# A change to a kernel

A Trainium2 kernel in raw Bass. Each change is traced through the code before it is run; then its result is given, and at the end why.

## The inputs

From the reference program:

~~~python
kernel_name = 'mk_adj_preln_d1_adj_r2_aa505f'
_drawn_inputs = setup_inputs
def setup_inputs(seed: int=0):
    np.random.seed(seed)
    _w = jnp.asarray
    def _rec_inputs():
        import jax
        import jax.numpy as jnp
        _gk = jax.random.key(seed)
        x = -0.000929 + 1 * jax.random.normal(jax.random.fold_in(_gk, 1), (8192, 128), jnp.float32)
        _w = (1.0 + jnp.arange(8192, dtype=jnp.float32)) ** (-0.5)
        _w = _w / _w.mean()
        _pij = jnp.clip(0.000488281 * _w[:, None] * _w[None, :], 0.0, 1.0)
        _a = jax.random.uniform(jax.random.fold_in(_gk, 2), (8192, 8192)) < _pij
        adj = _a.astype(jnp.int32)
        return (x, adj)
    x, adj = _rec_inputs()
    def _L0_gnn_setup():
        import jax, jax.numpy as jnp
        import numpy as np
        N = 4096
        IN = 128
        OUT = 128
        THR = 0.0001
        ALPHA = 0.2
        NEG = -1000000000.0
        key = jax.random.key(seed)
        k1, k2, k3, k4 = jax.random.split(key, 4)
        inp = jax.random.normal(k1, (N, IN), jnp.float32)
        W = jax.random.normal(k2, (IN, OUT), jnp.float32) * (1.414 * np.sqrt(2.0 / (IN + OUT)))
        a = jax.random.normal(k3, (2 * OUT, 1), jnp.float32) * (1.414 * np.sqrt(2.0 / (2 * OUT + 1)))
        adj = jax.random.randint(k4, (N, N), 0, 2, jnp.int32)
        return {'input': inp, 'W': W, 'a': a, 'adj': adj, 'M': N}
    _L0_gnn_all = _L0_gnn_setup()
    _L0_gnn_in = {k: v for k, v in _L0_gnn_all.items() if k in ('W', 'a')}
    del _L0_gnn_all
    return {'x': x, 'adj': adj, 'L0_gnn_W': _L0_gnn_in['W'], 'L0_gnn_a': _L0_gnn_in['a']}
def setup_inputs(seed=0):
    import zlib
    import numpy as np
    out = dict(_drawn_inputs(seed))
    spreads = {}
    factors = {}
    for name, (base, spread) in spreads.items():
        noise = np.random.default_rng([zlib.crc32(name.encode()), seed]).standard_normal(out[name].shape)
        drawn = base * np.exp(spread * noise) if base else spread * noise
        out[name] = jnp.asarray(drawn.astype(out[name].dtype))
    for name, factor in factors.items():
        out[name] = (out[name] * factor).astype(out[name].dtype)
    return out
~~~

## The kernel

This version passes the check below. Parts that the changes do not touch are left out, as marked.

~~~python
import concourse.bass as bass
from concourse import mybir
from contextlib import ExitStack
FP32 = mybir.dt.float32
BF16 = mybir.dt.bfloat16
I32 = mybir.dt.int32
ALU = mybir.AluOpType
ACT = mybir.ActivationFunctionType
AX = mybir.AxisListType.X
P = 128
LN_EPS = 1e-5
SLOPE = 0.2
THR = 1e-4
BIG = 1e30
VALID_ABOVE = -1e28
def gat_kernel(nc, x, adj, w, a, out):
    N, D = x.shape
    NT = N // P
    HALF = N // 2
    GT = 2
    NG = NT // GT
    NB = NG // 2
    CELLS = 1024
    PACK = N // CELLS
    BANK = 512
    SPLIT = 256
    RUN = 16
    SEGS = 4
    KEYS = 2 * SEGS * 8
    SLOTS = 32
    ROW = D + 1
    QT = 4
    NQ = NT // QT
    NX = 4
    XT = NT // NX
    DIAG = 8
    EXP_OFF = (127 + 10) * CELLS
    PEN = 1 << 20
    EXP_MASK = 0x7F800000
    table = nc.dram_tensor("table", (N, ROW), FP32, kind="Internal").ap()
    d_line = nc.dram_tensor("d_line", (N // P, P), FP32, kind="Internal").ap()
    x_t = x.rearrange("(t p) d -> p t d", p=P)
    out_t = out.rearrange("(t p) d -> p t d", p=P)
    table_t = table.rearrange("(t p) r -> p t r", p=P)
# ... lines 45 to 47 left out
    with ctx:
        def sb(name, shape, dt):
            return ctx.enter_context(nc.sbuf_tensor(name, shape, dt))
        def pb(name, shape, dt=FP32):
            return ctx.enter_context(nc.psum_tensor(name, shape, dt))
        def sem(name):
            return ctx.enter_context(nc.semaphore(name))
# ... lines 55 to 57 left out
        G = gbuf[:, :].rearrange("p (b i k r) -> p b i k r", b=2, i=GT, k=SLOTS)
        ident = sb("ident", [P, P], FP32)
# ... lines 60 to 64 left out
        V = sb("V", [P, GT, 2, KEYS], FP32)
# ... lines 66 to 76 left out
        need = sb("need", [GT, 2], I32)
        xm = sb("xm", [P, GT, SLOTS], FP32)
        e = sb("e", [P, GT, SLOTS], FP32)
        em = sb("em", [P, GT, SLOTS], FP32)
# ... lines 81 to 84 left out
        wts = sb("wts", [P, GT, SLOTS], FP32)
# ... lines 86 to 90 left out
        diag = sb("diag", [P, DIAG, P], FP32)
        x_in = sb("x_in", [P, 2, GT, D], FP32)
        h_in = sb("h_in", [P, 2, GT, ROW], FP32)
        negy = sb("negy", [P, GT, D], FP32)
        expy = sb("expy", [P, GT, D], FP32)
# ... lines 96 to 99 left out
        agg = banks[4:6]
# ... lines 101 to 123 left out
        FQ = 4
        f_adj = adj_ring[:, 0:2, :].rearrange("p h c -> p (h c)").rearrange("p (q c) -> p q c", q=FQ)
        f_z = f_adj.bitcast(FP32)
        f_e = adj_ring[:, 2:4, :].rearrange("p h c -> p (h c)").bitcast(FP32).rearrange("p (q c) -> p q c", q=FQ)
        f_d = mask_ring[:, :, :].rearrange("p r c -> p (r c)").bitcast(FP32).rearrange("p (q c) -> p q c", q=FQ)
        f_h = G[:, 0, :, :, :].rearrange("p i k r -> p (i k) r")
# ... lines 130 to 136 left out
        f_list = sb("f_list", [1, NT + 1], I32)
        f_counted = sb("f_counted", [1, 1], FP32)
        f_count = sb("f_count", [1, 1], I32)
        f_x = sb("f_x", [P, D], FP32)
        f_y = sb("f_y", [P, D], FP32)
        f_out = sb("f_out", [P, D], FP32)
        f_far = sb("f_far", [P, 1], FP32)
        f_max = sb("f_max", [P, FQ], FP32)
        f_sum = sb("f_sum", [P, FQ], FP32)
        f_signs = sb("f_signs", [P, FQ], FP32)
        f_row = sb("f_row", [P, 11], FP32)
        ident0 = sem("ident0")
        consts = sem("consts")
# ... lines 150 to 184 left out
        em_ready = sem("em_ready")
        q_ready = sem("q_ready")
        wts_ready = sem("wts_ready")
        diag_ready = sem("diag_ready")
        diag_used = sem("diag_used")
        xh_in = [sem(f"xh_in{u}") for u in range(2)]
        agg_ready = sem("agg_ready")
        negy_ready = sem("negy_ready")
        expy_ready = sem("expy_ready")
        out_ready = sem("out_ready")
        out_stored = [sem(f"out_stored{u}") for u in range(2)]
        flagT_ready = sem("flagT_ready")
        flag_col_ready = sem("flag_col_ready")
        flag_row_ready = sem("flag_row_ready")
        flags_ready = sem("flags_ready")
        f_const_in = sem("f_const_in")
        f_in = [sem(f"f_in{c}") for c in range(FQ)]
        f_x_in = sem("f_x_in")
        fchain = sem("fchain")
        f_pen_ready = sem("f_pen_ready")
        f_d_ready = sem("f_d_ready")
        f_z_ready = sem("f_z_ready")
        f_signs_ready = sem("f_signs_ready")
        f_m_ready = sem("f_m_ready")
        f_e_ready = sem("f_e_ready")
        f_y_ready = sem("f_y_ready")
# ... lines 211 to 214 left out
        f_T_ps_ready = sem("f_T_ps_ready")
# ... lines 216 to 220 left out
        f_stored = sem("f_stored")
        GATHER_STEPS = [(4, 6), (6, 7), (7, 8), (8, 9), (9, 10), (10, 12), (12, 16), (16, 24), (24, SLOTS)]
        DIAG_STEPS = [(DIAG, 12), (12, 16), (16, SLOTS)]
        NODE_STEPS = [range(NQ - 12, NQ - 6), range(NQ - 6, NQ)]
        F_CHUNKS = N // BANK
        F_CHAIN = 8
        F_BLOCK = 8
        def wait_mask(eng, g, r):
            if r == 0:
                eng.wait_ge(mask0_ready, g + 1)
            else:
                eng.wait_ge(mask_ready, 3 * g + r)
        class Order:
            def __init__(self, eng, s, base=0):
                self.eng, self.s, self.base, self.n = eng, s, base, 0
            def then(self, ins):
                ins.then_inc(self.s, 1)
                self.n += 1
            def settle(self, apart=False):
                self.eng.wait_ge(self.s, self.base + self.n)
                if apart:
                    stand_apart(self.eng)
        CONSTS = PACK + 10
        def stand_apart(eng):
            eng.sem_inc(wait_passed, 1)
        def for_flagged(eng, count, work):
            with eng.If(count > 0):
                with eng.Fori(0, NT // F_BLOCK) as jb:
                    with eng.If(count > jb * F_BLOCK):
                        with eng.Fori(0, F_BLOCK) as ji:
                            with eng.If(count > jb * F_BLOCK + ji):
                                work(jb * F_BLOCK + ji)
        block = ctx.enter_context(nc.Block())
        @block.sync
        def _(sp):
# ... lines 256 to 289 left out
            def f_tile(j):
                t = sp.value_load(f_list[0:1, bass.ds(j, 1)], min_val=0, max_val=NT - 1)
                sp.dma_start(f_x[:, :], x_t[:, t, :]).then_inc(f_x_in, 16)
                with sp.If(count > j + 1):
                    f_loads(j + 1)
                sp.wait_ge(f_out_ready, 2 * (j + 1))
                sp.dma_start(out_t[:, t, :], f_out[:, :]).then_inc(f_stored, 16)
                sp.wait_ge(f_stored, 16 * (j + 1))
                stand_apart(sp)
            body(0, True, False, False)
            with sp.Fori(1, NB - 1) as b:
                body(b, True, True, False)
            body(NB - 1, True, True, True)
            sp.wait_ge(packed_ready, 4 * NG)
            sp.wait_ge(d_stored, 16)
            sp.dma_start(mask_ring[:, :, :].rearrange("p r c -> p (r c)").bitcast(FP32),
                         d_line.rearrange("(o t) p -> o (t p)", o=1).to_broadcast([P, N])).then_inc(f_const_in, 16)
            sp.wait_ge(flags_ready, 1)
            count = sp.value_load(f_count[0:1, 0:1], min_val=0, max_val=NT)
            def f_loads(j):
                t = sp.value_load(f_list[0:1, bass.ds(j, 1)], min_val=0, max_val=NT - 1)
                for c in range(FQ):
                    if not (isinstance(j, int) and j == 0):
                        sp.wait_ge(f_signs_ready, (j - 1) * FQ + c + 1)
                        sp.wait_ge(f_e_ready, (j - 1) * FQ + c + 1)
                    sp.dma_start(f_adj[:, c, :], adj_q[:, t, c, :]).then_inc(f_in[c], 16)
            with sp.If(count > 0):
                f_loads(0)
            sp.wait_ge(agg_ready, NG - 1)
            sp.dma_start(f_h, table_t).then_inc(f_const_in, 16)
            body(NB, False, True, False)
            for u in range(2):
                sp.wait_ge(out_stored[u], 16 * NB)
            for_flagged(sp, count, lambda j: f_tile(j))
            sp.wait_ge(f_const_in, 32)
        @block.gpsimd
        def _(pool):
            pool.memset(ident[:, :], 0.0).then_inc(ident0, 1)
            pool.memset(pack_w[:, :, :], 0.0).then_inc(ident0, 1)
            pool.memset(center[:, :], -1.0 / D).then_inc(ident0, 1)
            pool.memset(eps[:, :], LN_EPS).then_inc(consts, 1)
            pool.memset(mean_w[:, :], 1.0 / D).then_inc(consts, 1)
            pool.memset(a_sb[:, 2:3], 1.0).then_inc(consts, 1)
            pool.iota(f_order[:, :], pattern=[[-1, NT]], base=NT, channel_multiplier=0,
                      allow_small_or_imprecise_dtypes=True).then_inc(consts, 1)
            pool.memset(f_far[:, :], -VALID_ABOVE).then_inc(consts, 1)
            pool.wait_ge(ident0, 3)
            pool.affine_select(out=center[:, :], in_=center[:, :], compare_op=ALU.not_equal, fill=1.0 - 1.0 / D,
                               base=0, pattern=[[-1, P]], channel_multiplier=1).then_inc(consts, 1)
            pool.affine_select(out=ident[:, :], in_=ident[:, :], compare_op=ALU.not_equal, fill=1.0, base=0,
                               pattern=[[-1, P]], channel_multiplier=1).then_inc(consts, 1)
            for k in range(PACK):
                pool.affine_select(out=pack_w[:, k, :], in_=pack_w[:, k, :], compare_op=ALU.not_equal,
                                   fill=float(CELLS << k), base=0, pattern=[[-1, P]],
                                   channel_multiplier=1).then_inc(consts, 1)
            pool.iota(cell_no[0:2, :].rearrange("p (a c) -> p a c", c=256), pattern=[[0, CELLS // 256], [1, 256]],
                      base=0, channel_multiplier=0, allow_small_or_imprecise_dtypes=True).then_inc(ident0, 1)
# ... lines 347 to 359 left out
            def emit(b, ahead, behind):
                if not ahead:
                    return
                for u in range(2):
                    g = 2 * b + u
                    pool.wait_ge(need_ready, g + 1)
                    pool.wait_ge(idx_ready, g + 1)
                    if behind:
                        pool.wait_ge(agg_ready, g - 1)
                    stand_apart(pool)
                    for i in range(GT):
                        left = pool.value_load(need[i:i + 1, u:u + 1], min_val=0, max_val=SLOTS * PEN)
                        def gather(k):
                            pool.indirect_dma_start(
                                out=G[:, u, i, k, :], out_offset=None, in_=table[:, :],
                                in_offset=bass.IndirectOffsetOnAxis(ap=idx[:, u, i, k:k + 1], axis=0),
                                bounds_check=N - 1, oob_is_err=False).then_inc(gathered[u], 16)
                        for k in range(GATHER_STEPS[0][0]):
                            gather(k)
                        for k0, k1 in GATHER_STEPS:
                            with pool.If(left < (SLOTS - k0) * PEN):
                                for k in range(k0, k1):
                                    gather(k)
                            with pool.Else():
                                pool.inc_swdge_sem([gathered[u]], [16 * (k1 - k0)])
            emit(0, True, False)
            with pool.Fori(1, NB) as b:
                emit(b, True, True)
            pool.wait_ge(flags_ready, 1)
            def f_tile(j):
                for c in range(FQ):
                    pool.wait_ge(f_in[c], 16 * (j + 1))
                    if c == 0:
                        pool.wait_ge(f_T_ps_ready, j * F_CHUNKS)
                    stand_apart(pool)
                    pool.tensor_scalar(f_e[:, c, :], f_adj[:, c, :], 0, -BIG, ALU.is_le, ALU.mult).then_inc(f_pen_ready, 1)
            count = pool.value_load(f_count[0:1, 0:1], min_val=0, max_val=NT)
            for_flagged(pool, count, f_tile)
        @block.scalar
        def _(act):
            act.wait_ge(consts, CONSTS)
            def node_step(n):
                if n < NQ:
                    act.wait_ge(xT_ps_ready, n + 1)
                    if n:
                        act.wait_ge(xc_ready, n)
                    nc.scalar.activation(xT[:, :], xT_ps[:, :], ACT.Copy).then_inc(xT_ready, 1)
                if n:
                    act.wait_ge(h_ps_ready, n)
                    nc.scalar.activation(ts[:, QT * (n - 1):QT * n, 0:D], h_ps[:, :].rearrange("p (t d) -> p t d", t=QT),
                                         ACT.Copy).then_inc(h_ready, 1)
                    if n % (NQ // NX) == 0:
                        c = n // (NQ // NX)
                        nc.scalar.activation(std[:, (c - 1) * XT:c * XT], var_ps[:, (c - 1) * XT:c * XT], ACT.Sqrt,
                                             bias=eps[:, 0:1]).then_inc(std_ready, 1)
                if n < NQ:
                    act.wait_ge(xc_ready, n + 1)
                    if n:
                        act.wait_ge(h_ps_ready, n)
                    nc.scalar.activation(sqT[:, :], xc_ps[:, :], ACT.Square).then_inc(sqT_ready, 1)
            def make_mask0(g, more):
                act.wait_ge(adj_in[0], 16 * (g + 1))
                if more:
                    act.wait_ge(packed_ready, 4 * (g - 1) + 1)
                nc.scalar.activation(mask_ring[:, 0, :], adj_ring[:, 0, :], ACT.Relu).then_inc(relu0_ready, 1)
                act.wait_ge(relu0_ready, g + 1)
                nc.scalar.activation(mask_ring[:, 0, :], mask_ring[:, 0, :], ACT.Sign).then_inc(mask0_ready, 1)
            def emit(b, ahead, behind):
                for u in range(2):
                    if ahead:
                        make_mask0(2 * b + u, behind or u)
                    if not behind:
                        for n in NODE_STEPS[u]:
                            node_step(n)
                        if u:
                            node_step(NQ)
                        continue
                    g = 2 * b + u - 2
                    act.wait_ge(em_ready, g + 1)
                    nc.scalar.activation(q[:, :, :], em[:, :, :], ACT.Exp).then_inc(q_ready, 1)
                    act.wait_ge(wts_ready, g + 1)
                    stand_apart(act)
                    for i in range(GT):
                        left = act.value_load(need[i:i + 1, u:u + 1], min_val=0, max_val=SLOTS * PEN)
                        base = (GT * g + i) * SLOTS
                        def diagonals(k0, k1):
                            for k in range(k0, k1):
                                if behind == "first" and i == 0 and u == 0 and k < DIAG:
                                    pass
                                else:
                                    act.wait_ge(diag_used, base + k - DIAG + 1)
                                nc.scalar.activation(diag[:, k % DIAG, :], ident[:, :], ACT.Copy,
                                                     scale=wts[:, i, k:k + 1]).then_inc(diag_ready, 1)
                        diagonals(0, DIAG)
                        for k0, k1 in DIAG_STEPS:
                            with act.If(left < (SLOTS - k0) * PEN):
                                diagonals(k0, k1)
                            with act.Else():
                                act.drain().then_inc(diag_ready, k1 - k0)
                    act.wait_ge(agg_ready, g + 1)
                    y = agg[u][:, 0:GT * D].rearrange("p (i d) -> p i d", i=GT)
                    nc.scalar.activation(negy[:, :, :], y, ACT.Relu, scale=-1.0).then_inc(negy_ready, 1)
                    act.wait_ge(negy_ready, g + 1)
                    if behind != "first" or u:
                        act.wait_ge(out_ready, g)
                    nc.scalar.activation(expy[:, :, :], negy[:, :, :], ACT.Exp, scale=-1.0).then_inc(expy_ready, 1)
            for n in range(NODE_STEPS[0][0]):
                node_step(n)
            emit(0, True, False)
            emit(1, True, "first")
            with act.Fori(2, NB) as b:
                emit(b, True, True)
            emit(NB, False, True)
            act.wait_ge(flags_ready, 1)
            def f_tile(j):
                t = act.value_load(f_list[0:1, bass.ds(j, 1)], min_val=0, max_val=NT - 1)
                for c in range(FQ):
                    act.wait_ge(f_d_ready, j * FQ + c + 1)
                    stand_apart(act)
                    nc.scalar.activation(f_z[:, c, :], f_e[:, c, :], ACT.Identity,
                                         bias=s_all[:, bass.ds(t, 1)]).then_inc(f_z_ready, 1)
                act.wait_ge(f_m_ready, j + 1)
                for c in range(FQ):
                    act.wait_ge(f_e_ready, j * FQ + c + 1)
                    nc.scalar.activation(f_e[:, c, :], f_e[:, c, :], ACT.Exp, bias=f_row[:, 0:1],
                                         accum_out=f_sum[:, c:c + 1]).then_inc(f_q_ready, 1)
                for c in range(FQ):
                    act.wait_ge(f_z_ready, j * FQ + c + 1)
                    act.wait_ge(f_signs_ready, j * FQ + c)
                    nc.scalar.activation(f_sign, f_z[:, c, :], ACT.Sign, bias=f_far[:, 0:1],
                                         accum_out=f_signs[:, c:c + 1]).then_inc(f_signs_ready, 1)
                for c in range(F_CHUNKS):
                    act.wait_ge(f_T_ps_ready, j * F_CHUNKS + c + 1)
                    if c >= 2:
                        act.wait_ge(f_T_used, j * F_CHUNKS + c - 1)
                    nc.scalar.activation(f_T[:, c % 2, :], banks[c % 2][:, :], ACT.Copy).then_inc(f_T_ready, 1)
                act.wait_ge(f_y_ready, j + 1)
                nc.scalar.activation(negy[:, 0, :], f_y[:, :], ACT.Relu, scale=-1.0).then_inc(f_negy_ready, 1)
                act.wait_ge(f_negy_ready, j + 1)
                nc.scalar.activation(expy[:, 0, :], negy[:, 0, :], ACT.Exp, scale=-1.0).then_inc(f_expy_ready, 1)
            count = act.value_load(f_count[0:1, 0:1], min_val=0, max_val=NT)
            for_flagged(act, count, f_tile)
        @block.vector
        def _(dve):
            v = Order(dve, vchain)
# ... lines 505 to 508 left out
            def node_step(n):
                dve.wait_ge(sqT_ready, n + 1)
                if n:
                    dve.wait_ge(h_ps_ready, n)
                nc.vector.tensor_scalar(relT[:, :], xc_ps[:, :], 0.0, None, ALU.max).then_inc(relT_ready, 1)
                if n % (NQ // NX) == 1 and n > 1:
                    inverse_std(n // (NQ // NX) - 1)
# ... lines 516 to 586 left out
            def scores(b, g, u, o):
                dve.wait_ge(gathered[u], 16 * GT * SLOTS * b)
                o.then(nc.vector.scalar_tensor_tensor(xm[:, :, :], pen[:, u, :, :], -BIG / PEN, G[:, u, :, :, D],
                                                      ALU.mult, ALU.add))
                o.settle()
                o.then(nc.vector.tensor_tensor(att[:, :, :], xm[:, :, :],
                                               s_all[:, bass.ds(GT * g, GT)].unsqueeze(2).to_broadcast([P, GT, SLOTS]),
                                               ALU.add))
                o.settle()
                o.then(nc.vector.scalar_tensor_tensor(e[:, :, :], att[:, :, :], SLOPE, att[:, :, :], ALU.mult, ALU.max))
                o.settle()
                o.then(nc.vector.tensor_reduce(r_max[:, :], e[:, :, :], AX, ALU.max))
                o.then(nc.vector.tensor_scalar(valid[:, :, :], e[:, :, :], VALID_ABOVE, None, ALU.is_gt))
                o.settle()
                nc.vector.tensor_tensor(em[:, :, :], e[:, :, :], r_max[:, :].unsqueeze(2).to_broadcast([P, GT, SLOTS]),
                                        ALU.subtract).then_inc(em_ready, 1)
                o.then(nc.vector.tensor_reduce(r_deg[:, :], valid[:, :, :], AX, ALU.add))
            def weights(g, u, o, first):
                dve.wait_ge(q_ready, g + 1)
                o.then(nc.vector.tensor_reduce(r_sum[:, :], q[:, :, :], AX, ALU.add))
                o.settle()
                o.then(nc.vector.reciprocal(r_inv[:, :], r_sum[:, :]))
                o.settle()
                o.then(nc.vector.tensor_tensor(att[:, :, :], q[:, :, :],
                                               r_inv[:, :].unsqueeze(2).to_broadcast([P, GT, SLOTS]), ALU.mult))
                o.then(nc.vector.scalar_tensor_tensor(r_gain[:, :], r_inv[:, :], THR, r_deg[:, :], ALU.is_gt, ALU.mult))
                o.settle()
                o.then(nc.vector.scalar_tensor_tensor(keep[:, :, :], att[:, :, :], THR, att[:, :, :], ALU.is_ge, ALU.mult))
                o.settle()
                nc.vector.tensor_tensor(wts[:, :, :], keep[:, :, :],
                                        r_gain[:, :].unsqueeze(2).to_broadcast([P, GT, SLOTS]), ALU.mult).then_inc(wts_ready, 1)
            def finish(b, g, u, o):
                dve.wait_ge(expy_ready, g + 1)
                dve.wait_ge(xh_in[u], 32 * b)
                y = agg[u][:, 0:GT * D].rearrange("p (i d) -> p i d", i=GT)
                o.then(nc.vector.scalar_tensor_tensor(elu1[:, :, :], y, 0.0, expy[:, :, :], ALU.max, ALU.add))
                o.settle()
                if not (isinstance(b, int) and b == 1):
                    dve.wait_ge(out_stored[u], 16 * (b - 1))
                nc.vector.scalar_tensor_tensor(out_sb[:, u, :, :], elu1[:, :, :], -1.0, x_in[:, u, :, :],
                                               ALU.add, ALU.add).then_inc(out_ready, 1)
            def emit(b, ahead, behind, o):
                for u in range(2):
                    g = 2 * b + u
                    more = behind or u
                    nodes = [] if behind else list(NODE_STEPS[u])
                    def between():
                        if nodes:
                            node_step(nodes.pop(0))
                    if ahead:
                        make_mask(g, 1, more)
                        between()
                    if behind:
                        scores(b, g - 2, u, o)
                    if ahead:
                        make_mask(g, 2, more)
                        between()
                    if behind:
                        weights(g - 2, u, o, False)
                    if ahead:
                        make_mask(g, 3, more)
                        between()
                        take_keys(g, 0, o)
                        between()
                        take_keys(g, 1, o)
                        between()
                        decode(g, u, o)
                        between()
                    if behind:
                        finish(b, g - 2, u, o)
                    if ahead:
                        dve.wait_ge(pensT_ready, g + 1)
                        nc.vector.tensor_reduce(need[:, u:u + 1], pensT, AX, ALU.min).then_inc(need_ready, 1)
                    if not behind and u:
                        node_scores()
# ... lines 662 to 687 left out
            v.settle()
            nc.vector.tensor_copy(f_count[:, :], f_counted[:, :]).then_inc(flags_ready, 1)
            o = Order(dve, vloop, peeled + (NB - 2) * per_body)
            emit(NB, False, True, o)
            o.settle()
            dve.wait_ge(flags_ready, 1)
            count = dve.value_load(f_count[0:1, 0:1], min_val=0, max_val=NT)
            dve.wait_ge(f_const_in, 32)
            def f_tile(j):
                t = dve.value_load(f_list[0:1, bass.ds(j, 1)], min_val=0, max_val=NT - 1)
                o = Order(dve, fchain, j * F_CHAIN)
                neg_m, z_max, m_slope, m_one, signs, deg, z_sum, inv, gain, least, scale = (
                    f_row[:, c:c + 1] for c in range(11))
                for c in range(FQ):
                    dve.wait_ge(f_pen_ready, j * FQ + c + 1)
                    stand_apart(dve)
                    nc.vector.tensor_tensor_reduce(out=f_e[:, c, :], in0=f_e[:, c, :], in1=f_d[:, c, :], scale=1.0,
                                                   scalar=-3.0 * BIG, op0=ALU.add, op1=ALU.max,
                                                   accum_out=f_max[:, c:c + 1]).then_inc(f_d_ready, 1)
                dve.wait_ge(f_d_ready, (j + 1) * FQ)
                o.then(nc.vector.tensor_reduce(z_max, f_max[:, :], AX, ALU.max))
                o.settle()
                o.then(nc.vector.tensor_scalar(m_slope, z_max, s_all[:, bass.ds(t, 1)], -SLOPE, ALU.add, ALU.mult))
                o.then(nc.vector.tensor_scalar(m_one, z_max, s_all[:, bass.ds(t, 1)], -1.0, ALU.add, ALU.mult))
                o.settle()
                nc.vector.tensor_tensor(neg_m, m_slope, m_one, ALU.min).then_inc(f_m_ready, 1)
                for c in range(FQ):
                    dve.wait_ge(f_z_ready, j * FQ + c + 1)
                    nc.vector.scalar_tensor_tensor(f_e[:, c, :], f_z[:, c, :], SLOPE, f_z[:, c, :],
                                                   ALU.mult, ALU.max).then_inc(f_e_ready, 1)
                dve.wait_ge(f_q_ready, (j + 1) * FQ)
                o.then(nc.vector.tensor_reduce(z_sum, f_sum[:, :], AX, ALU.add))
                o.settle()
                nc.vector.tensor_scalar(least, z_sum, THR, None, ALU.mult).then_inc(f_least_ready, 1)
                dve.wait_ge(f_least_ready, j + 1)
                for c in range(FQ):
                    nc.vector.scalar_tensor_tensor(f_e[:, c, :], f_e[:, c, :], least, f_e[:, c, :],
                                                   ALU.is_ge, ALU.mult).then_inc(f_w_ready, 1)
                dve.wait_ge(f_signs_ready, (j + 1) * FQ)
                o.then(nc.vector.tensor_reduce(signs, f_signs[:, :], AX, ALU.add))
                o.then(nc.vector.reciprocal(inv, z_sum))
                o.settle()
                o.then(nc.vector.tensor_scalar(deg, signs, float(N), 0.5, ALU.add, ALU.mult))
                o.settle()
                o.then(nc.vector.scalar_tensor_tensor(gain, inv, THR, deg, ALU.is_gt, ALU.mult))
                o.settle()
                nc.vector.tensor_tensor(scale, gain, inv, ALU.mult).then_inc(f_scale_ready, 1)
                assert o.n == F_CHAIN, o.n
                dve.wait_ge(f_scale_ready, j + 1)
                dve.wait_ge(f_T_used, (j + 1) * F_CHUNKS)
                nc.vector.scalar_tensor_tensor(f_y[:, :], agg[0][:, 0:D], scale,
                                               f_h[:, bass.ds(t, 1), 0:D].rearrange("p t d -> p (t d)"),
                                               ALU.mult, ALU.add).then_inc(f_y_ready, 1)
                dve.wait_ge(f_expy_ready, j + 1)
                dve.wait_ge(f_x_in, 16 * (j + 1))
                nc.vector.scalar_tensor_tensor(elu1[:, 0, :], f_y[:, :], 0.0, expy[:, 0, :],
                                               ALU.max, ALU.add).then_inc(f_out_ready, 1)
                dve.wait_ge(f_out_ready, 2 * j + 1)
                nc.vector.scalar_tensor_tensor(f_out[:, :], elu1[:, 0, :], -1.0, f_x[:, :],
                                               ALU.add, ALU.add).then_inc(f_out_ready, 1)
                dve.wait_ge(f_stored, 16 * (j + 1))
                stand_apart(dve)
            for_flagged(dve, count, f_tile)
        @block.tensor
        def _(pe):
            pe.wait_ge(consts, CONSTS)
            pe.wait_ge(w_in, 48)
            nc.tensor.transpose(misc[:, 0:P], w_sb[:, :], ident[:, :]).then_inc(wT_ps_ready, 1)
            pe.wait_ge(wT_ready, 1)
            nc.tensor.matmul(misc[:, P:P + 3], wT[:, :], a_sb[:, :], start=True, stop=True).then_inc(wa_ps_ready, 1)
# ... lines 758 to 765 left out
            def node_step(n):
                pe.wait_ge(xT_ready, n + 1)
                if n:
                    pe.wait_ge(relT_ready, n)
                    pe.wait_ge(sqT_ready, n)
                nc.tensor.matmul(xc_ps[:, :], center[:, :], xT[:, :], start=True, stop=True).then_inc(xc_ready, 1)
                if n + 1 < NQ:
                    transposes(n + 1)
                pe.wait_ge(relT_ready, n + 1)
                pe.wait_ge(sqT_ready, n + 1)
                if n:
                    pe.wait_ge(h_ready, n)
                for i in range(QT):
                    cols = slice(i * P, (i + 1) * P)
                    t = QT * n + i
                    nc.tensor.matmul(var_ps[:, t:t + 1], sqT[:, cols], mean_w[:, :], start=True, stop=True)
                    nc.tensor.matmul(ds_ps[:, t, :], relT[:, cols], wa[:, :], start=True, stop=True)
                    last = nc.tensor.matmul(h_ps[:, i * D:(i + 1) * D], relT[:, cols], w_sb[:, :], start=True, stop=True)
                last.then_inc(h_ps_ready, 1)
# ... lines 785 to 826 left out
            def emit(b, ahead, behind, first=False):
                for u in range(2):
                    g = 2 * b + u
                    nodes = [] if behind else list(NODE_STEPS[u])
                    if ahead:
                        for r in range(4):
                            pack(g, r, behind or u)
                            for _ in range(1 + r % 2):
                                if nodes:
                                    if u:
                                        pe.wait_ge(need_ready, u)
                                    node_step(nodes.pop(0))
                    if behind:
                        weigh(b, g - 2, u, first)
                    if ahead:
                        pe.wait_ge(pens_ready, g + 1)
                        if behind or u:
                            pe.wait_ge(need_ready, g)
                        if not behind and u:
                            pe.wait_ge(std_ready, NX)
                        nc.tensor.transpose(pensT, pens[:, :], ident[:, :]).then_inc(pensT_ready, 1)
                    if not behind and u:
                        pe.wait_ge(h_ready, NQ)
                        pe.wait_ge(d_ok_ready, 1)
                        nc.tensor.transpose(misc[0:NT, 0:P], d_ok[:, :], ident[:, :]).then_inc(dT_ps_ready, 1)
            emit(0, True, False)
            emit(1, True, True, True)
            with pe.Fori(2, NB) as b:
                emit(b, True, True)
            pe.wait_ge(need_ready, NG)
            nc.tensor.transpose(small[0:NT, 384:384 + P], flag_all[:, :], ident[:, :]).then_inc(flagT_ready, 1)
            pe.wait_ge(flag_col_ready, 1)
            nc.tensor.transpose(small[0:1, 0:NT], f_flag_c[:, :], ident[0:NT, 0:NT]).then_inc(flag_row_ready, 1)
            emit(NB, False, True)
            pe.wait_ge(flags_ready, 1)
            pe.wait_ge(f_const_in, 32)
            pe.wait_ge(out_ready, NG)
            def f_tile(j):
                def f_transposes(c):
                    if c >= 2:
                        pe.wait_ge(f_T_ready, j * F_CHUNKS + c - 1)
                    pe.wait_ge(f_w_ready, j * FQ + c // 4 + 1)
                    for i in range(QT):
                        c0 = (c % 4 * QT + i) * P
                        last = nc.tensor.transpose(banks[c % 2][:, i * P:(i + 1) * P],
                                                   f_e[:, c // 4, c0:c0 + P], ident[:, :])
                    last.then_inc(f_T_ps_ready, 1)
                f_transposes(0)
                for c in range(F_CHUNKS):
                    if c + 1 < F_CHUNKS:
                        f_transposes(c + 1)
                    pe.wait_ge(f_T_ready, j * F_CHUNKS + c + 1)
                    for i in range(QT):
                        last = nc.tensor.matmul(agg[0][:, 0:D], f_T[:, c % 2, i * P:(i + 1) * P],
                                                f_h[:, QT * c + i, 0:D], start=(c == 0 and i == 0),
                                                stop=(c == F_CHUNKS - 1 and i == QT - 1))
                    last.then_inc(f_T_used, 1)
                pe.wait_ge(f_stored, 16 * (j + 1))
                stand_apart(pe)
            count = pe.value_load(f_count[0:1, 0:1], min_val=0, max_val=NT)
            for_flagged(pe, count, f_tile)
_INS = ["x", "adj", "L0_gnn_W", "L0_gnn_a"]
_OUTS = [((8192, 128), "float32")]
def kernel(**inputs):
    import numpy as _np
    import concourse.bacc as _bacc
    from concourse import mybir as _mybir
    from concourse.bass_utils import run_bass_kernel_spmd as _run
    nc = _bacc.Bacc("TRN2", target_bir_lowering=False, num_devices=1)
    arrays, args = {}, []
    for name in _INS:
        a = _np.ascontiguousarray(inputs[name])
        arrays[f"in_{name}_dram"] = a
        args.append(nc.dram_tensor(f"in_{name}_dram", a.shape, _mybir.dt.from_np(a.dtype), kind="ExternalInput").ap())
    for i, (shape, dtype) in enumerate(_OUTS):
        dt = _mybir.dt.from_np(_np.dtype(dtype))
        args.append(nc.dram_tensor(f"out_{i}_dram", shape, dt, kind="ExternalOutput").ap())
    gat_kernel(nc, *args)
    r = _run(nc, [arrays], core_ids=[0])
    return r.results[0]["out_0_dram"]
~~~

## The check

Each version is built for the chip and then run in the instruction-level simulator with its race detector on. The run must end, and the outputs must be finite and agree with the reference within bounds. A version can fail by a data race, a semaphore race, a deadlock, NaN or inf, wrong values, a read of memory that it has not written, or a refusal by the build. The simulator fills memory that was never written with NaN and refuses most reads of bytes that still belong to an earlier tile.

## Change 1, to the kernel above

~~~diff
--- before.py
+++ after.py
@@ -12,6 +12,7 @@
 SLOPE = 0.2
 THR = 1e-4
 BIG = 1e30
+F_BIG = 4e28
 VALID_ABOVE = -1e28
 def gat_kernel(nc, x, adj, w, a, out):
     N, D = x.shape
@@ -141,6 +142,7 @@
         f_y = sb("f_y", [P, D], FP32)
         f_out = sb("f_out", [P, D], FP32)
         f_far = sb("f_far", [P, 1], FP32)
+        f_big = sb("f_big", [P, 1], FP32)
         f_max = sb("f_max", [P, FQ], FP32)
         f_sum = sb("f_sum", [P, FQ], FP32)
         f_signs = sb("f_signs", [P, FQ], FP32)
@@ -224,7 +226,8 @@
         NODE_STEPS = [range(NQ - 12, NQ - 6), range(NQ - 6, NQ)]
         F_CHUNKS = N // BANK
         F_CHAIN = 8
-        F_BLOCK = 8
+        F_BLOCK = 9
+        assert (NT - 1) % F_BLOCK == 0
         def wait_mask(eng, g, r):
             if r == 0:
                 eng.wait_ge(mask0_ready, g + 1)
@@ -240,16 +243,16 @@
                 self.eng.wait_ge(self.s, self.base + self.n)
                 if apart:
                     stand_apart(self.eng)
-        CONSTS = PACK + 10
+        CONSTS = PACK + 11
         def stand_apart(eng):
             eng.sem_inc(wait_passed, 1)
-        def for_flagged(eng, count, work):
-            with eng.If(count > 0):
-                with eng.Fori(0, NT // F_BLOCK) as jb:
-                    with eng.If(count > jb * F_BLOCK):
+        def for_other_flagged(eng, count, work):
+            with eng.If(count > 1):
+                with eng.Fori(0, (NT - 1) // F_BLOCK) as jb:
+                    with eng.If(count > jb * F_BLOCK + 1):
                         with eng.Fori(0, F_BLOCK) as ji:
-                            with eng.If(count > jb * F_BLOCK + ji):
-                                work(jb * F_BLOCK + ji)
+                            with eng.If(count > jb * F_BLOCK + ji + 1):
+                                work(jb * F_BLOCK + ji + 1)
         block = ctx.enter_context(nc.Block())
         @block.sync
         def _(sp):
@@ -320,7 +323,9 @@
             body(NB, False, True, False)
             for u in range(2):
                 sp.wait_ge(out_stored[u], 16 * NB)
-            for_flagged(sp, count, lambda j: f_tile(j))
+            with sp.If(count > 0):
+                f_tile(0)
+            for_other_flagged(sp, count, f_tile)
             sp.wait_ge(f_const_in, 32)
         @block.gpsimd
         def _(pool):
@@ -333,6 +338,7 @@
             pool.iota(f_order[:, :], pattern=[[-1, NT]], base=NT, channel_multiplier=0,
                       allow_small_or_imprecise_dtypes=True).then_inc(consts, 1)
             pool.memset(f_far[:, :], -VALID_ABOVE).then_inc(consts, 1)
+            pool.memset(f_big[:, :], F_BIG).then_inc(consts, 1)
             pool.wait_ge(ident0, 3)
             pool.affine_select(out=center[:, :], in_=center[:, :], compare_op=ALU.not_equal, fill=1.0 - 1.0 / D,
                                base=0, pattern=[[-1, P]], channel_multiplier=1).then_inc(consts, 1)
@@ -385,16 +391,6 @@
             emit(0, True, False)
             with pool.Fori(1, NB) as b:
                 emit(b, True, True)
-            pool.wait_ge(flags_ready, 1)
-            def f_tile(j):
-                for c in range(FQ):
-                    pool.wait_ge(f_in[c], 16 * (j + 1))
-                    if c == 0:
-                        pool.wait_ge(f_T_ps_ready, j * F_CHUNKS)
-                    stand_apart(pool)
-                    pool.tensor_scalar(f_e[:, c, :], f_adj[:, c, :], 0, -BIG, ALU.is_le, ALU.mult).then_inc(f_pen_ready, 1)
-            count = pool.value_load(f_count[0:1, 0:1], min_val=0, max_val=NT)
-            for_flagged(pool, count, f_tile)
         @block.scalar
         def _(act):
             act.wait_ge(consts, CONSTS)
@@ -424,6 +420,35 @@
                 nc.scalar.activation(mask_ring[:, 0, :], adj_ring[:, 0, :], ACT.Relu).then_inc(relu0_ready, 1)
                 act.wait_ge(relu0_ready, g + 1)
                 nc.scalar.activation(mask_ring[:, 0, :], mask_ring[:, 0, :], ACT.Sign).then_inc(mask0_ready, 1)
+            def finish_group(b, g, u, first=False):
+                act.wait_ge(em_ready, g + 1)
+                nc.scalar.activation(q[:, :, :], em[:, :, :], ACT.Exp).then_inc(q_ready, 1)
+                act.wait_ge(wts_ready, g + 1)
+                stand_apart(act)
+                for i in range(GT):
+                    left = act.value_load(need[i:i + 1, u:u + 1], min_val=0, max_val=SLOTS * PEN)
+                    base = (GT * g + i) * SLOTS
+                    def diagonals(k0, k1):
+                        for k in range(k0, k1):
+                            if first and i == 0 and u == 0 and k < DIAG:
+                                pass
+                            else:
+                                act.wait_ge(diag_used, base + k - DIAG + 1)
+                            nc.scalar.activation(diag[:, k % DIAG, :], ident[:, :], ACT.Copy,
+                                                 scale=wts[:, i, k:k + 1]).then_inc(diag_ready, 1)
+                    diagonals(0, DIAG)
+                    for k0, k1 in DIAG_STEPS:
+                        with act.If(left < (SLOTS - k0) * PEN):
+                            diagonals(k0, k1)
+                        with act.Else():
+                            act.drain().then_inc(diag_ready, k1 - k0)
+                act.wait_ge(agg_ready, g + 1)
+                y = agg[u][:, 0:GT * D].rearrange("p (i d) -> p i d", i=GT)
+                nc.scalar.activation(negy[:, :, :], y, ACT.Relu, scale=-1.0).then_inc(negy_ready, 1)
+                act.wait_ge(negy_ready, g + 1)
+                if not first or u:
+                    act.wait_ge(out_ready, g)
+                nc.scalar.activation(expy[:, :, :], negy[:, :, :], ACT.Exp, scale=-1.0).then_inc(expy_ready, 1)
             def emit(b, ahead, behind):
                 for u in range(2):
                     if ahead:
@@ -434,45 +459,22 @@
                         if u:
                             node_step(NQ)
                         continue
-                    g = 2 * b + u - 2
-                    act.wait_ge(em_ready, g + 1)
-                    nc.scalar.activation(q[:, :, :], em[:, :, :], ACT.Exp).then_inc(q_ready, 1)
-                    act.wait_ge(wts_ready, g + 1)
-                    stand_apart(act)
-                    for i in range(GT):
-                        left = act.value_load(need[i:i + 1, u:u + 1], min_val=0, max_val=SLOTS * PEN)
-                        base = (GT * g + i) * SLOTS
-                        def diagonals(k0, k1):
-                            for k in range(k0, k1):
-                                if behind == "first" and i == 0 and u == 0 and k < DIAG:
-                                    pass
-                                else:
-                                    act.wait_ge(diag_used, base + k - DIAG + 1)
-                                nc.scalar.activation(diag[:, k % DIAG, :], ident[:, :], ACT.Copy,
-                                                     scale=wts[:, i, k:k + 1]).then_inc(diag_ready, 1)
-                        diagonals(0, DIAG)
-                        for k0, k1 in DIAG_STEPS:
-                            with act.If(left < (SLOTS - k0) * PEN):
-                                diagonals(k0, k1)
-                            with act.Else():
-                                act.drain().then_inc(diag_ready, k1 - k0)
-                    act.wait_ge(agg_ready, g + 1)
-                    y = agg[u][:, 0:GT * D].rearrange("p (i d) -> p i d", i=GT)
-                    nc.scalar.activation(negy[:, :, :], y, ACT.Relu, scale=-1.0).then_inc(negy_ready, 1)
-                    act.wait_ge(negy_ready, g + 1)
-                    if behind != "first" or u:
-                        act.wait_ge(out_ready, g)
-                    nc.scalar.activation(expy[:, :, :], negy[:, :, :], ACT.Exp, scale=-1.0).then_inc(expy_ready, 1)
+                    finish_group(b, 2 * b + u - 2, u, behind == "first")
             for n in range(NODE_STEPS[0][0]):
                 node_step(n)
             emit(0, True, False)
             emit(1, True, "first")
             with act.Fori(2, NB) as b:
                 emit(b, True, True)
-            emit(NB, False, True)
-            act.wait_ge(flags_ready, 1)
-            def f_tile(j):
+            def f_scores(j):
                 t = act.value_load(f_list[0:1, bass.ds(j, 1)], min_val=0, max_val=NT - 1)
+                for c in range(FQ):
+                    act.wait_ge(f_in[c], 16 * (j + 1))
+                    if c == 0 and not isinstance(j, int):
+                        act.wait_ge(f_T_ps_ready, j * F_CHUNKS)
+                    stand_apart(act)
+                    nc.scalar.activation(f_e[:, c, :], f_adj[:, c, :], ACT.Relu, scale=-F_BIG,
+                                         bias=f_big[:, 0:1]).then_inc(f_pen_ready, 1)
                 for c in range(FQ):
                     act.wait_ge(f_d_ready, j * FQ + c + 1)
                     stand_apart(act)
@@ -483,11 +485,15 @@
                     act.wait_ge(f_e_ready, j * FQ + c + 1)
                     nc.scalar.activation(f_e[:, c, :], f_e[:, c, :], ACT.Exp, bias=f_row[:, 0:1],
                                          accum_out=f_sum[:, c:c + 1]).then_inc(f_q_ready, 1)
-                for c in range(FQ):
+            def f_sums(j):
+                def signs(c):
                     act.wait_ge(f_z_ready, j * FQ + c + 1)
-                    act.wait_ge(f_signs_ready, j * FQ + c)
+                    if c:
+                        act.wait_ge(f_signs_ready, j * FQ + c)
                     nc.scalar.activation(f_sign, f_z[:, c, :], ACT.Sign, bias=f_far[:, 0:1],
                                          accum_out=f_signs[:, c:c + 1]).then_inc(f_signs_ready, 1)
+                for c in range(FQ):
+                    signs(c)
                 for c in range(F_CHUNKS):
                     act.wait_ge(f_T_ps_ready, j * F_CHUNKS + c + 1)
                     if c >= 2:
@@ -497,8 +503,18 @@
                 nc.scalar.activation(negy[:, 0, :], f_y[:, :], ACT.Relu, scale=-1.0).then_inc(f_negy_ready, 1)
                 act.wait_ge(f_negy_ready, j + 1)
                 nc.scalar.activation(expy[:, 0, :], negy[:, 0, :], ACT.Exp, scale=-1.0).then_inc(f_expy_ready, 1)
+            def f_tile(j):
+                f_scores(j)
+                f_sums(j)
+            finish_group(NB, NG - 2, 0)
+            act.wait_ge(flags_ready, 1)
             count = act.value_load(f_count[0:1, 0:1], min_val=0, max_val=NT)
-            for_flagged(act, count, f_tile)
+            with act.If(count > 0):
+                f_scores(0)
+            finish_group(NB, NG - 1, 1)
+            with act.If(count > 0):
+                f_sums(0)
+            for_other_flagged(act, count, f_tile)
         @block.vector
         def _(dve):
             v = Order(dve, vchain)
@@ -688,21 +704,16 @@
             v.settle()
             nc.vector.tensor_copy(f_count[:, :], f_counted[:, :]).then_inc(flags_ready, 1)
             o = Order(dve, vloop, peeled + (NB - 2) * per_body)
-            emit(NB, False, True, o)
-            o.settle()
-            dve.wait_ge(flags_ready, 1)
-            count = dve.value_load(f_count[0:1, 0:1], min_val=0, max_val=NT)
-            dve.wait_ge(f_const_in, 32)
-            def f_tile(j):
+            neg_m, z_max, m_slope, m_one, signs, deg, z_sum, inv, gain, least, scale = (
+                f_row[:, c:c + 1] for c in range(11))
+            def f_scores(j):
                 t = dve.value_load(f_list[0:1, bass.ds(j, 1)], min_val=0, max_val=NT - 1)
                 o = Order(dve, fchain, j * F_CHAIN)
-                neg_m, z_max, m_slope, m_one, signs, deg, z_sum, inv, gain, least, scale = (
-                    f_row[:, c:c + 1] for c in range(11))
                 for c in range(FQ):
                     dve.wait_ge(f_pen_ready, j * FQ + c + 1)
                     stand_apart(dve)
-                    nc.vector.tensor_tensor_reduce(out=f_e[:, c, :], in0=f_e[:, c, :], in1=f_d[:, c, :], scale=1.0,
-                                                   scalar=-3.0 * BIG, op0=ALU.add, op1=ALU.max,
+                    nc.vector.tensor_tensor_reduce(out=f_e[:, c, :], in0=f_d[:, c, :], in1=f_e[:, c, :], scale=1.0,
+                                                   scalar=-3e38, op0=ALU.subtract, op1=ALU.max,
                                                    accum_out=f_max[:, c:c + 1]).then_inc(f_d_ready, 1)
                 dve.wait_ge(f_d_ready, (j + 1) * FQ)
                 o.then(nc.vector.tensor_reduce(z_max, f_max[:, :], AX, ALU.max))
@@ -715,6 +726,8 @@
                     dve.wait_ge(f_z_ready, j * FQ + c + 1)
                     nc.vector.scalar_tensor_tensor(f_e[:, c, :], f_z[:, c, :], SLOPE, f_z[:, c, :],
                                                    ALU.mult, ALU.max).then_inc(f_e_ready, 1)
+                return o
+            def f_weights(j, o):
                 dve.wait_ge(f_q_ready, (j + 1) * FQ)
                 o.then(nc.vector.tensor_reduce(z_sum, f_sum[:, :], AX, ALU.add))
                 o.settle()
@@ -723,6 +736,8 @@
                 for c in range(FQ):
                     nc.vector.scalar_tensor_tensor(f_e[:, c, :], f_e[:, c, :], least, f_e[:, c, :],
                                                    ALU.is_ge, ALU.mult).then_inc(f_w_ready, 1)
+            def f_finish(j, o):
+                t = dve.value_load(f_list[0:1, bass.ds(j, 1)], min_val=0, max_val=NT - 1)
                 dve.wait_ge(f_signs_ready, (j + 1) * FQ)
                 o.then(nc.vector.tensor_reduce(signs, f_signs[:, :], AX, ALU.add))
                 o.then(nc.vector.reciprocal(inv, z_sum))
@@ -747,7 +762,27 @@
                                                ALU.add, ALU.add).then_inc(f_out_ready, 1)
                 dve.wait_ge(f_stored, 16 * (j + 1))
                 stand_apart(dve)
-            for_flagged(dve, count, f_tile)
+            def f_tile(j):
+                o = f_scores(j)
+                f_weights(j, o)
+                f_finish(j, o)
+            scores(NB, NG - 2, 0, o)
+            weights(NG - 2, 0, o, False)
+            finish(NB, NG - 2, 0, o)
+            dve.wait_ge(flags_ready, 1)
+            count = dve.value_load(f_count[0:1, 0:1], min_val=0, max_val=NT)
+            with dve.If(count > 0):
+                dve.wait_ge(f_const_in, 16)
+                fo = f_scores(0)
+            scores(NB, NG - 1, 1, o)
+            weights(NG - 1, 1, o, False)
+            with dve.If(count > 0):
+                f_weights(0, fo)
+            finish(NB, NG - 1, 1, o)
+            with dve.If(count > 0):
+                dve.wait_ge(f_const_in, 32)
+                f_finish(0, fo)
+            for_other_flagged(dve, count, f_tile)
         @block.tensor
         def _(pe):
             pe.wait_ge(consts, CONSTS)
@@ -860,7 +895,7 @@
             emit(NB, False, True)
             pe.wait_ge(flags_ready, 1)
             pe.wait_ge(f_const_in, 32)
-            pe.wait_ge(out_ready, NG)
+            pe.wait_ge(out_ready, NG - 1)
             def f_tile(j):
                 def f_transposes(c):
                     if c >= 2:
@@ -881,10 +916,12 @@
                                                 f_h[:, QT * c + i, 0:D], start=(c == 0 and i == 0),
                                                 stop=(c == F_CHUNKS - 1 and i == QT - 1))
                     last.then_inc(f_T_used, 1)
-                pe.wait_ge(f_stored, 16 * (j + 1))
+                pe.wait_ge(f_y_ready, j + 1)
                 stand_apart(pe)
             count = pe.value_load(f_count[0:1, 0:1], min_val=0, max_val=NT)
-            for_flagged(pe, count, f_tile)
+            with pe.If(count > 0):
+                f_tile(0)
+            for_other_flagged(pe, count, f_tile)
 _INS = ["x", "adj", "L0_gnn_W", "L0_gnn_a"]
 _OUTS = [((8192, 128), "float32")]
 def kernel(**inputs):
~~~

### Trace

1. The hunks in order.
 - `F_BIG = 4e28` and a new tile `f_big` [P, 1] FP32.
 - `F_BLOCK` 8 to 9, with an assert; `CONSTS` becomes PACK + 11; `for_flagged` becomes `for_other_flagged`, shifted by one.
 - SP: tile 0 peeled as `f_tile(0)`.
 - Pool: a memset of `f_big`; the penalty `f_tile` is removed.
 - ACT: `finish_group` is split out; `f_scores` now computes the penalty into `f_e`; `f_sums` takes the rest; `f_scores(0)` runs between groups NG-2 and NG-1.
 - DVE: the reduce swaps operands and subtracts; the tile is cut into `f_scores`, `f_weights`, `f_finish`, interleaved with group NG-1; the wait on `f_const_in` falls from 32 to 16 before `f_scores(0)`, with 32 before `f_finish(0)`.
 - PE: `out_ready` NG to NG - 1; the tile end waits `f_y_ready` rather than `f_stored`.

2. Loop counts. N = 8192, so NT = 64, NG = 32, NB = 16. (64 - 1) % 9 = 0, and 63 / 9 = 7 blocks. First work is j = 0*9 + 0 + 1 = 1; last is 6*9 + 8 + 1 = 63. With tile 0 peeled, 0..63 are covered once, guarded by `count > j`. SP, ACT, DVE and PE all use this form.

3. Constants. One memset on `consts` is added and CONSTS rises by one, so ACT and PE still wait for all of them. `f_big` is written by Pool before ACT's `act.wait_ge(consts, CONSTS)`. Its row is 4 bytes per partition.

4. Are the new values right? ACT gives Relu(-4e28*adj + 4e28): 0 for adj = 1, 4e28 for adj = 0. DVE forms d - that, so an invalid entry is about -4e28. Adding s and the 0.2 slope gives about -8e27, whose Exp is 0. The sign pass adds 1e28 to z: -3e28 gives -1, a valid entry +1. The reduce seed -3e38 is within FP32 range. The int32 input in SBUF has the shape that Pool's instruction took, and ACTIVATE takes bias as a [P, 1] operand. The values hold.

5. Is `f_e` free when ACT writes it? It lies in `adj_ring[:, 2:4]`. ACT waits `f_in[c]`, whose DMA SP issues after `packed_ready, 4 * NG`. For j >= 1, `f_T_ps_ready, j * 16` covers the transposes that read the previous tile. That closes it.

6. Could the interleaving hang? ACT: finish_group(30), f_scores(0), finish_group(31), f_sums(0). DVE: group 30, f_scores(0), scores and weights of 31, f_weights(0), finish(31), f_finish(0). ACT's `f_d_ready`, `f_m_ready` and `f_e_ready` come from DVE's f_scores(0); DVE's `f_pen_ready` and `f_z_ready` come from ACT's f_scores(0). ACT then waits `em_ready, 32`, which DVE's scores(31) raises without needing ACT again. weights(31) needs `q_ready`, issued next by ACT. PE weighs 31 from those diagonals, and SP's `f_h` load needs only `agg_ready` 31. No cycle appears; weigh and body are partly left out.

7. PE's weaker waits. `agg[0]` belongs to group 30; its DVE reader raises `out_ready` to 31 = NG - 1, and ACT's Relu read precedes `expy_ready`, which that DVE work waited for. So `agg[0]` is free. Group 31 uses `agg[1]`. At the tile end, `f_y_ready, j + 1` marks the read of `agg[0]`; the transpose banks were read by ACT before `f_T_ready`, which PE waited for through c = 15.

8. Scratch shared with group 31. f_sums(0) overwrites `negy[:, 0]` and `expy[:, 0]` after `f_y_ready, 1`, which DVE raises after finish(31) has consumed expy. `elu1` is rewritten by DVE after several settled steps following finish(31). The dropped `f_signs_ready` wait at c = 0 is covered for j >= 1 by `f_y_ready, j`, since DVE waited for all signs first. Where `f_sign` and `f_T` lie is in left-out lines.

9. `f_h` is G half 0. The load waits `agg_ready, 31`, so PE has read group 30; scores(31) reads half 1. DVE's `f_h` read and PE's both stay behind 32.

10. Now the lowered wait, `dve.wait_ge(f_const_in, 16)`. Which increments can meet it? SP issues two DMAs on that semaphore: the broadcast of `d_line` into `f_d`, `.then_inc(f_const_in, 16)`, and later `sp.dma_start(f_h, table_t).then_inc(f_const_in, 16)`. Between them SP waits `flags_ready` and `agg_ready, NG - 1`, and may start f_loads(0). None of those waits on the first DMA's completion.

11. Could the second be issued before DVE passes its wait? The gate is `agg_ready` 31, raised by PE for group 30. DVE's finish(30), which stands before the wait, itself needs `expy_ready` 31, hence `agg_ready` 31 already. So the gate is open by the time DVE arrives, and nothing makes SP hold the second DMA until DVE has passed. Both can be in flight: the first contributes 0..16 and the second 0..16, and 16 may be 8 + 8, or all from `f_h`.

12. Does one queue settle it? Both are SP DMAs. The Trainium skill, in "DMA: Bandwidth & Descriptors", says completion is not FIFO per issuing engine, and that two DMAs in flight sharing a semaphore let a wait pass before the first has fully landed. Issue order is therefore no closure. The earlier wait for 32, the full sum of both, had no such ambiguity, and PE's and SP's waits for 32 keep it.

13. Does the branch run? Row 0 has expected degree about 0.000488 * 45 * 8192 = 180, above SLOTS = 32, so tile 0 should be flagged, count > 0, and the wait executes. What follows is a read of `f_d` in the tensor_tensor_reduce.

14. Weighing: the arithmetic, loop counts, PE waits and scratch reuse close; the `f_const_in` wait for 16 does not, because increments from two unordered DMAs can satisfy it. The forecast is a semaphore race at DVE's wait before `f_scores(0)`; the remaining doubt is whether the detector holds two DMAs of one queue to be ordered.

Verdict before the run: it fails with a semaphore race (chance of passing: 22 in 100).

### Result

The version failed with a semaphore race.

~~~text
SemaphoreRace: DVE (I-4560) waits for semaphore $161 f_const_in >= 16, which can be met by SP (I-234) (incremented it to 16) and also by SP (I-279) (incremented it to 32): on hardware the wait may pass after either.
~~~

## Trying a fix

Steps 10 to 12 found it: DVE (I-4560) waits for f_const_in >= 16, which SP's `f_d` load (I-234) or its `f_h` load (I-279) can meet. The repair must order I-279's increments after I-234's, so SP waits for 16 before issuing the `f_h` load.

~~~diff
--- before.py
+++ after.py
@@ -320,4 +320,5 @@
                 f_loads(0)
             sp.wait_ge(agg_ready, NG - 1)
+            sp.wait_ge(f_const_in, 16)
             sp.dma_start(f_h, table_t).then_inc(f_const_in, 16)
             body(NB, False, True, False)
~~~

Only the `f_d` load can now raise the count to 16, so DVE's wait proves that load complete and orders its read of `f_d`. The waits for 32 keep their meaning. The first load needs nothing issued later, so SP cannot deadlock at the new wait, and no semaphore or space is added. A fault hidden in the interleaved tile 0, such as scratch declared in left-out lines, is the remaining risk. Chance of passing: 85 in 100.

The patched version passed the check.

The pass confirms that this cures the fault: the count of 16 now belongs to the `f_d` load, and DVE's lowered wait stays. What it gives up is the overlap of the two loads. SP, which also issues what follows in `body(NB, False, True, False)`, now holds there, even when `count` is 0. Ordering I-279's increments after I-234's was not the only repair, although the try says that it must be done: a semaphore of its own for `f_h`, with each wait for 32 replaced by a wait on both semaphores, would cure the fault without that hold. The patched version was not run on a chip.

## Why change 1 failed

The rule is in the message and in the Trainium skill's page "DMA: Bandwidth & Descriptors": completion is not FIFO per issuing engine. An increment that a wait did not count is safe when ordered after the wait or after the counted increments. The wait for 32, the full sum, protected these lines before. On a chip too the wait could pass before the first DMA has fully landed; no chip run shows it.

The trace in hindsight. The forecast was right, and by the true cause. Steps 10 to 12 decided it, and they hold. The doubt left in step 14, whether the detector treats two DMAs of one queue as ordered, is settled by the message for these two: it does not take their completions as ordered. Steps 6 and 8 rested partly on left-out lines (weigh, body, and the place of `f_sign` and `f_T`); the patched version's simulator pass met no deadlock or race there.

To carry over. When a wait on a semaphore shared by two DMAs is lowered from the full sum to the first one's share, check whether the second can be issued before the waiter has passed and also before the first has landed. Order after either is enough, and the wait races only when neither holds; issue order on one queue does not make the count belong to the first.
